# A change to a kernel

A Trainium2 kernel in Tile for eight cores. Each change is traced through the code before it is run; then its result is given, and at the end why.

## The inputs

From the reference program:

~~~python
kernel_name = 'mk_recurrent_d1_jaxref_r8_1aa4d4'
_drawn_inputs = setup_float32
def setup_float32(seed: int=0):
    np.random.seed(seed)
    _w = jnp.asarray
    def _L0_attn_setup():
        import jax, jax.numpy as jnp
        import numpy as np
        DIM = 128
        DIM_HEADS = 128
        HEADS = 8
        DHEAD = DIM_HEADS // HEADS
        EPS = 1e-06
        def _l2norm(t, axis=-1):
            n = jnp.sqrt(jnp.sum(t * t, axis=axis, keepdims=True))
            return t / jnp.maximum(n, 1e-12)
        key = jax.random.key(0)
        k1, k2, k3 = jax.random.split(key, 3)
        x = jax.random.normal(k1, (8, 512, DIM), dtype=jnp.float32)
        norm_weight = jnp.ones((DIM,), dtype=jnp.float32)
        w_qkv = jax.random.normal(k2, (3 * DIM_HEADS, DIM), dtype=jnp.float32) * (1.0 / np.sqrt(DIM))
        temperature = jnp.zeros((HEADS, 1, 1), dtype=jnp.float32)
        w_out = jax.random.normal(k3, (DIM, DIM_HEADS), dtype=jnp.float32) * (1.0 / np.sqrt(DIM_HEADS))
        return {'x': x, 'norm_weight': norm_weight, 'w_qkv': w_qkv, 'temperature': temperature, 'w_out': w_out}
    _L0_attn_in = _L0_attn_setup()
    def _L0_ffn_setup():
        import jax, jax.numpy as jnp
        import numpy as np
        B, S, D, E, F = (2, 256, 128, 8, 512)
        key = jax.random.key(0)
        ks = jax.random.split(key, 4)
        return {'hidden_states': jax.random.normal(ks[0], (B, S, D), dtype=jnp.float32), 'Wr': jax.random.normal(ks[1], (D, E), dtype=jnp.float32) * (1.0 / np.sqrt(D)), 'W1': jax.random.normal(ks[2], (E, D, F), dtype=jnp.float32) * (1.0 / np.sqrt(D)), 'b1': jnp.zeros((E, F), dtype=jnp.float32), 'W2': jax.random.normal(ks[3], (E, F, D), dtype=jnp.float32) * (1.0 / np.sqrt(F)), 'b2': jnp.zeros((E, D), dtype=jnp.float32)}
    _L0_ffn_in = _L0_ffn_setup()
    _d = {'L0_attn_x': _L0_attn_in['x'], 'L0_attn_norm_weight': _L0_attn_in['norm_weight'], 'L0_attn_w_qkv': _L0_attn_in['w_qkv'], 'L0_attn_temperature': _L0_attn_in['temperature'], 'L0_attn_w_out': _L0_attn_in['w_out'], 'L0_ffn_Wr': _L0_ffn_in['Wr'], 'L0_ffn_W1': _L0_ffn_in['W1'], 'L0_ffn_b1': _L0_ffn_in['b1'], 'L0_ffn_W2': _L0_ffn_in['W2'], 'L0_ffn_b2': _L0_ffn_in['b2']}
    _x0 = _d['L0_attn_x']
    _d['L0_attn_x'] = jax.random.normal(jax.random.fold_in(jax.random.key(0), 1), (2, 1024, 128), dtype=_x0.dtype)
    del _x0
    return _d
def setup_float32(seed=0):
    import zlib
    import numpy as np
    out = dict(_drawn_inputs(seed))
    spreads = {'L0_attn_norm_weight': (1.0, 0.6),
     'L0_attn_temperature': (0.0, 2.0),
     'L0_ffn_b1': (0.0, 0.8),
     'L0_ffn_b2': (0.0, 0.8)}
    factors = {}
    for name, (base, spread) in spreads.items():
        noise = np.random.default_rng([zlib.crc32(name.encode()), seed]).standard_normal(out[name].shape)
        drawn = base * np.exp(spread * noise) if base else spread * noise
        out[name] = jnp.asarray(drawn.astype(out[name].dtype))
    for name, factor in factors.items():
        out[name] = (out[name] * factor).astype(out[name].dtype)
    return out
def setup_inputs():
    return {k: jnp.asarray(v).astype(jnp.bfloat16) for k, v in setup_float32(0).items()}
~~~

## The kernel

This version passes the check below.

~~~python
from concourse import bass, mybir
F32 = mybir.dt.float32
BF = mybir.dt.bfloat16
ACT = mybir.ActivationFunctionType
ALU = mybir.AluOpType
AX = mybir.AxisListType
NE, FF, D = 8, 512, 128
def input_shard_spec():
    return {"L0_attn_x": ("core_a", ("core_b", "hbm"), None)}
def kernel(tc, ins, outs):
    nc = tc.nc
    x, out = ins["L0_attn_x"], outs[0]
    wr, w1, w2 = ins["L0_ffn_Wr"], ins["L0_ffn_W1"], ins["L0_ffn_W2"]
    b1, b2 = ins["L0_ffn_b1"], ins["L0_ffn_b2"]
    wqkv, wout = ins["L0_attn_w_qkv"], ins["L0_attn_w_out"]
    nw, temp = ins["L0_attn_norm_weight"], ins["L0_attn_temperature"]
    with (
        tc.sbuf_pool(name="cst", bufs=1) as cst,
        tc.sbuf_pool(name="wk", bufs=1) as wk,
        tc.sbuf_pool(name="hp", bufs=3) as hp,
        tc.psum_pool(name="ph", bufs=4) as php,
        tc.psum_pool(name="po", bufs=2) as pop,
        tc.psum_pool(name="pm", bufs=2) as pmp,
    ):
        pid = nc.vector.partition_id()
        bsel = nc.vector.snap(pid - pid % 4).with_bounds(min_val=0, max_val=4)
        def mm(o, l, r, **k):
            k.setdefault("start", True)
            k.setdefault("stop", True)
            nc.tensor.matmul(o, lhsT=l, rhs=r, **k)
        x_sb = cst.tile([128, 2, D], BF, name="x_sb")
        nc.sync.dma_start(out=x_sb[:], in_=x.rearrange("o (p j) d -> p (o j) d", j=2))
        w1_sb = [cst.tile([128, FF], BF, name=f"w1_{e}") for e in range(NE)]
        w2_sb = [cst.tile([128, 4, D], BF, name=f"w2_{e}") for e in range(NE)]
        for e in range(NE):
            nc.sync.dma_start(out=w1_sb[e][:], in_=w1[e])
            nc.sync.dma_start(out=w2_sb[e][:], in_=w2[e].rearrange("(p c) d -> p c d", c=4))
        wr_sb = cst.tile([128, NE], BF, name="wr_sb")
        b1r = cst.tile([NE, FF], BF, name="b1r")
        wq_sb = cst.tile([128, 3, D], BF, name="wq_sb")
        wo_sb = cst.tile([128, D], BF, name="wo_sb")
        b2r = cst.tile([NE, D], BF, name="b2r")
        nw_sb = cst.tile([128, 1], BF, name="nw_sb")
        tp_sb = cst.tile([8, 1], BF, name="tp_sb")
        nc.scalar.dma_start(out=wr_sb[:], in_=wr[:, :])
        nc.scalar.dma_start(out=b1r[:], in_=b1[:, :])
        nc.scalar.dma_start(out=wq_sb[:], in_=wqkv.rearrange("(t p) c -> p t c", p=128))
        nc.scalar.dma_start(out=wo_sb[:], in_=wout[:, :])
        nc.gpsimd.dma_start(out=b2r[:], in_=b2[:, :])
        nc.gpsimd.dma_start(out=nw_sb[:], in_=nw.rearrange("(p o) -> p o", o=1))
        nc.gpsimd.dma_start(out=tp_sb[:], in_=temp[:, :, 0])
        ident = cst.tile([128, 128], BF, name="ident")
        nc.gpsimd.memset(ident[:], 1.0)
        nc.gpsimd.affine_select(out=ident[:], in_=ident[:], compare_op=ALU.is_equal, fill=0.0, base=0,
                                pattern=[[-1, 128]], channel_multiplier=1)
        identf = cst.tile([128, 128], F32, name="identf")
        nc.gpsimd.tensor_copy(identf[:], ident[:])
        ones = cst.tile([128, 128], BF, name="ones")
        nc.gpsimd.memset(ones[:], 1.0)
        onesf = cst.tile([128, 1], F32, name="onesf")
        nc.gpsimd.memset(onesf[:], 1.0)
        ev = cst.tile([128, 2], F32, name="ev")
        nc.gpsimd.memset(ev[:], -0.5)
        ee = cst.tile([128, 1], F32, name="ee")
        nc.gpsimd.memset(ee[:], 2.718281828459045)
        blk = cst.tile([128, 8, 16], F32, name="blk")
        nc.gpsimd.memset(blk[:], 0.0)
        nc.gpsimd.affine_select(out=blk[:], in_=blk[:], compare_op=ALU.is_ge, fill=-1e30, base=0,
                                pattern=[[-16, 8], [0, 16]], channel_multiplier=1)
        nc.gpsimd.affine_select(out=blk[:], in_=blk[:], compare_op=ALU.is_ge, fill=-1e30, base=15,
                                pattern=[[16, 8], [0, 16]], channel_multiplier=-1)
        e8 = cst.tile([8, 8, 16], F32, name="e8")
        nc.gpsimd.memset(e8[:], 1.0)
        nc.gpsimd.affine_select(out=e8[:], in_=e8[:], compare_op=ALU.is_equal, fill=0.0, base=0,
                                pattern=[[-1, 8], [0, 16]], channel_multiplier=1)
        io8i = cst.tile([128, NE], mybir.dt.int32, name="io8i")
        nc.gpsimd.iota(io8i[:], pattern=[[1, NE]], base=0, channel_multiplier=0)
        io8 = cst.tile([128, NE], F32, name="io8")
        nc.gpsimd.tensor_copy(io8[:], io8i[:])
        st = wk.tile([128, 2, 6], F32, name="st")
        mv = wk.tile([128, 2, 2], F32, name="mv")
        for j in range(2):
            nc.vector.bn_stats(st[:, j, :], x_sb[:, j, :])
            nc.vector.bn_aggr(mv[:, j, :], st[:, j, :])
        mean, var = mv[:, :, 0], mv[:, :, 1]
        uw = wk.tile([128, 2, 2], F32, name="uw")
        nc.vector.tensor_scalar(uw[:, 0, :], var, 1.0, 1e-5, ALU.mult, ALU.add)
        nc.vector.tensor_scalar(uw[:, 1, :], var, 1.0 + 1e-6, 1e-11, ALU.mult, ALU.add)
        sd = wk.tile([128, 2, 2], F32, name="sd")
        nc.scalar.activation(sd[:], uw[:], ACT.Sqrt)
        rs = wk.tile([128, 2, 2], F32, name="rs")
        nc.vector.reciprocal(rs[:], sd[:])
        rstd = rs[:, 0, :]
        qt = wk.tile([128, 2], F32, name="qt")
        nc.vector.tensor_mul(qt[:], rs[:, 1, :], sd[:, 0, :])
        xn = wk.tile([128, 2, D], BF, name="xn")
        for j in range(2):
            nc.vector.tensor_scalar(xn[:, j, :], x_sb[:, j, :], mv[:, j, 0:1], rs[:, 0, j:j + 1], ALU.subtract, ALU.mult)
        xnT = wk.tile([128, 256], BF, name="xnT")
        p = pmp.tile([128, 256], BF, name="p_xnT", tag="pm")
        for j in range(2):
            nc.tensor.transpose(p[:, j * 128:(j + 1) * 128], xn[:, j, :], ident[:])
        nc.vector.tensor_copy(xnT[:], p[:])
        b1T = cst.tile([128, 4, NE], F32, name="b1T")
        p = pmp.tile([128, 4, NE], BF, name="p_b1", tag="pm")
        for c in range(4):
            nc.tensor.transpose(p[:, c, :], b1r[:, c::4], ident[:NE, :NE])
        nc.vector.tensor_copy(b1T[:], p[:])
        xr = wk.tile([128, 2, D], BF, name="xr")
        for j in range(2):
            nc.vector.tensor_scalar(xr[:, j, :], xn[:, j, :], qt[:, j:j + 1], None, ALU.mult)
        pg = pmp.tile([128, 128], F32, name="p_g", tag="pm")
        for j in range(2):
            mm(pg[:], xr[:, j, :], xr[:, j, :], start=j == 0, stop=j == 1)
        gm = wk.tile([128, 128], BF, name="gm")
        nc.vector.tensor_copy(gm[:], pg[:])
        gall = wk.tile([128, 8, 128], BF, name="gall")
        with tc.collective(replica_groups=[list(range(8))], shared_outs=[gall[:]], sems=1) as cc:
            inc = cc.remote_dma_broadcast_einops(gall[:], gm[:], remote_sem=cc.sems[0], repeat="R p f -> S p R f")
            cc.wait_inc(cc.sems[0], inc, acquire=[gall[:]])
        xT = wk.tile([128, 256], BF, name="xT")
        p = pmp.tile([128, 256], BF, name="p_xT", tag="pm")
        for j in range(2):
            nc.tensor.transpose(p[:, j * 128:(j + 1) * 128], x_sb[:, j, :], ident[:])
        nc.vector.tensor_copy(xT[:], p[:])
        pl = pmp.tile([128, 3, NE], F32, name="p_l", tag="pm")
        for j in range(2):
            mm(pl[:, j, :], xT[:, j * 128:(j + 1) * 128], wr_sb[:])
        mm(pl[:, 2, :], ones[:], wr_sb[:])
        lg = wk.tile([128, 3, NE], F32, name="lg")
        nc.vector.tensor_copy(lg[:], pl[:])
        nmean = wk.tile([128, 2], F32, name="nmean")
        nc.vector.tensor_scalar(nmean[:], mean, -1.0, None, ALU.mult)
        lc = wk.tile([128, 2, NE], F32, name="lc")
        for j in range(2):
            nc.vector.scalar_tensor_tensor(lc[:, j, :], lg[:, 2, :], nmean[:, j:j + 1], lg[:, j, :], ALU.mult, ALU.add)
        mx = wk.tile([128, 2, 8], F32, name="mx")
        ix = wk.tile([128, 2, 8], mybir.dt.uint32, name="ix")
        for j in range(2):
            nc.vector.max_with_indices(mx[:, j, :], ix[:, j, :], lc[:, j, :])
        ixf = wk.tile([128, 2], F32, name="ixf")
        nc.vector.tensor_copy(ixf[:], ix[:, :, 0])
        mask = wk.tile([128, 2, NE], F32, name="mask")
        maskb = wk.tile([128, 2, NE], BF, name="maskb")
        for j in range(2):
            nc.vector.tensor_scalar(mask[:, j, :], io8[:], ixf[:, j:j + 1], None, ALU.is_equal)
        nc.vector.tensor_copy(maskb[:], mask[:])
        ly = wk.tile([128, 2, NE], F32, name="ly")
        for j in range(2):
            nc.vector.tensor_scalar(ly[:, j, :], lc[:, j, :], mx[:, j, 0:1], rs[:, 0, j:j + 1], ALU.subtract, ALU.mult)
        th = wk.tile([128, 2, NE], F32, name="th")
        nc.scalar.activation(th[:], ly[:], ACT.Tanh, scale=0.5)
        dn = wk.tile([128, 2, NE], F32, name="dn")
        nc.vector.tensor_scalar(dn[:], th[:], -1.0, 1.0, ALU.mult, ALU.add)
        nc.vector.reciprocal(dn[:], dn[:])
        ex = wk.tile([128, 2, NE], F32, name="ex")
        nc.vector.scalar_tensor_tensor(ex[:], th[:], 1.0, dn[:], ALU.add, ALU.mult)
        pm = wk.tile([128, 2], F32, name="pm")
        nc.vector.reduce_sum(pm[:], ex[:], axis=AX.X)
        nc.vector.reciprocal(pm[:], pm[:])
        pmh = wk.tile([128, 2], F32, name="pmh")
        nc.vector.tensor_scalar(pmh[:], pm[:], 0.5, None, ALU.mult)
        pq = wk.tile([128, 2], F32, name="pq")
        nc.vector.tensor_mul(pq[:], pmh[:], qt[:])
        p = pmp.tile([NE, 256], BF, name="p_mT", tag="pm")
        for j in range(2):
            nc.tensor.transpose(p[:, j * 128:(j + 1) * 128], maskb[:, j, :], ident[:])
        maskT = wk.tile([NE, 256], BF, name="maskT")
        nc.vector.tensor_copy(maskT[:], p[:])
        pb = pmp.tile([128, 2, D], F32, name="p_b2", tag="pm")
        for j in range(2):
            mm(pb[:, j, :], maskT[:, j * 128:(j + 1) * 128], b2r[:])
        acc = wk.tile([128, 2, D], F32, name="acc")
        nc.vector.tensor_copy(acc[:], pb[:])
        hts = {}
        def up(e):
            ht = hp.tile([128, 4, 256], BF, name="ht")
            hts[e] = ht
            for half in range(2):
                ph = php.tile([128, 2, 256], F32, name="ph")
                for k in range(2):
                    mm(ph[:, k, :], w1_sb[e][:, half * 2 + k::4], xnT[:])
                for k in range(2):
                    c = half * 2 + k
                    nc.scalar.activation(ht[:, c, :], ph[:, k, :], ACT.Gelu, bias=b1T[:, c, e:e + 1])
        def down(e):
            po = pop.tile([128, 2, D], F32, name="po")
            for j in range(2):
                for c in range(4):
                    mm(po[:, j, :], hts[e][:, c, j * 128:(j + 1) * 128], w2_sb[e][:, c, :], start=c == 0, stop=c == 3)
            for j in range(2):
                nc.vector.scalar_tensor_tensor(acc[:, j, :], po[:, j, :], mask[:, j, e:e + 1], acc[:, j, :], ALU.mult, ALU.add)
        def attention():
            wT = cst.tile([128, 3, D], BF, name="wT")
            p = pmp.tile([128, 3, D], BF, name="p_wT", tag="pm")
            nwf = cst.tile([128, 1], F32, name="nwf")
            nc.vector.tensor_copy(nwf[:], nw_sb[:])
            nc.tensor.transpose(p[:, 0, :], wq_sb[:, 0, :], ident[:])
            nc.tensor.transpose(p[:, 1, :], wq_sb[:, 1, :], ident[:])
            nc.tensor.transpose(p[:, 2, :], wo_sb[:], ident[:])
            nc.vector.tensor_scalar(wT[:, 0:2, :], p[:, 0:2, :], nwf[:], None, ALU.mult)
            nc.vector.tensor_copy(wT[:, 2, :], p[:, 2, :])
            tpf = cst.tile([8, 1], F32, name="tpf")
            nc.gpsimd.tensor_copy(tpf[:], tp_sb[:])
            et8 = cst.tile([8, 1], F32, name="et8")
            nc.gpsimd.tensor_tensor(et8[:], ee[:8, :], tpf[:], ALU.pow)
            pe = pmp.tile([128, 1], F32, name="p_e", tag="pm")
            mm(pe[:], e8[:].rearrange("p a b -> p (a b)"), et8[:])
            et = cst.tile([128, 1], F32, name="et")
            nc.vector.tensor_copy(et[:], pe[:])
            yield
            gs = wk.tile([128, 128], BF, name="gs")
            g2 = wk.tile([128, 2, 128], F32, name="g2")
            nc.vector.tensor_add(g2[:], gall[:, bass.ds(bsel, 2), :], gall[:, bass.ds(bsel + 2, 2), :])
            nc.vector.tensor_add(gs[:], g2[:, 0, :], g2[:, 1, :])
            pa = pmp.tile([128, 256], F32, name="p_a", tag="pm")
            mm(pa[:], gs[:], wT[:, 0:2, :].rearrange("p a b -> p (a b)"))
            a = wk.tile([128, 2, D], F32, name="a")
            nc.vector.tensor_copy(a[:], pa[:])
            wTf = wk.tile([128, 2, D], F32, name="wTf")
            nc.gpsimd.tensor_copy(wTf[:], wT[:, 0:2, :])
            yield
            pr = wk.tile([128, 2, D], F32, name="pr")
            nc.vector.tensor_mul(pr[:], a[:], wT[:, 0:2, :])
            pn = pmp.tile([128, 2], F32, name="p_n", tag="pm")
            for k in range(2):
                mm(pn[:, k:k + 1], pr[:, k, :], onesf[:])
            n2 = wk.tile([128, 2], F32, name="n2")
            nc.vector.tensor_scalar(n2[:], pn[:], 1e-24, None, ALU.max)
            rn = wk.tile([128, 2], F32, name="rn")
            nc.gpsimd.tensor_tensor(rn[:], n2[:], ev[:], ALU.pow)
            rq = wk.tile([128, 1], F32, name="rq")
            nc.gpsimd.tensor_mul(rq[:], rn[:, 0:1], et[:])
            ps = pmp.tile([128, 128], F32, name="p_s", tag="pm")
            mm(ps[:], wTf[:, 1, :], a[:, 0, :])
            s_t = wk.tile([128, 128], F32, name="s_t")
            nc.vector.tensor_scalar(s_t[:], ps[:], rn[:, 1:2], None, ALU.mult)
            yield
            ps2 = pmp.tile([128, 128], F32, name="p_s2", tag="pm")
            nc.tensor.transpose(ps2[:], s_t[:], identf[:])
            sim = wk.tile([128, 128], F32, name="sim")
            nc.vector.scalar_tensor_tensor(sim[:], ps2[:], rq[:], blk[:].rearrange("p a b -> p (a b)"), ALU.mult, ALU.add)
            smx = wk.tile([128, 1], F32, name="smx")
            nc.vector.reduce_max(smx[:], sim[:], axis=AX.X)
            bs = wk.tile([128, 1], F32, name="bs")
            nc.vector.tensor_scalar(bs[:], smx[:], -0.5, None, ALU.mult)
            tt = wk.tile([128, 128], F32, name="tt")
            nc.scalar.activation(tt[:], sim[:], ACT.Tanh, scale=0.5, bias=bs[:])
            dd = wk.tile([128, 128], F32, name="dd")
            nc.vector.tensor_scalar(dd[:], tt[:], -1.0, 1.0, ALU.mult, ALU.add)
            nc.vector.reciprocal(dd[:], dd[:])
            ex2 = wk.tile([128, 128], F32, name="ex2")
            sm = wk.tile([128, 1], F32, name="sm")
            nc.vector.scalar_tensor_tensor(ex2[:], tt[:], 1.0, dd[:], ALU.add, ALU.mult, accum_out=sm[:])
            nc.vector.reciprocal(sm[:], sm[:])
            at = wk.tile([128, 128], BF, name="at")
            nc.vector.tensor_scalar(at[:], ex2[:], sm[:], None, ALU.mult)
            yield
            p1 = pmp.tile([128, 128], F32, name="p_t1", tag="pm")
            mm(p1[:], at[:], wT[:, 2, :])
            t1 = wk.tile([128, 128], BF, name="t1")
            nc.vector.tensor_copy(t1[:], p1[:])
            p2 = pmp.tile([128, 128], F32, name="p_mt", tag="pm")
            mm(p2[:], wq_sb[:, 2, :], t1[:])
            mt = wk.tile([128, 128], BF, name="mt")
            nc.vector.tensor_scalar(mt[:], p2[:], nwf[:], None, ALU.mult)
            yield
            p3 = pmp.tile([128, 2, D], F32, name="p_so", tag="pm")
            sc = wk.tile([128, 2, D], F32, name="sc")
            for j in range(2):
                mm(p3[:, j, :], xnT[:, j * 128:(j + 1) * 128], mt[:])
                nc.vector.tensor_scalar(sc[:, j, :], p3[:, j, :], pq[:, j:j + 1], None, ALU.mult)
            hts["sc"] = sc
            yield
        att = attention()
        next(att)
        up(0)
        for e in range(NE):
            if e + 1 < NE:
                up(e + 1)
            down(e)
            if e >= 2:
                next(att, None)
        sc = hts["sc"]
        tz = wk.tile([128, 2, D], F32, name="tz")
        g = wk.tile([128, 2, D], F32, name="g")
        o = wk.tile([128, 2, D], BF, name="o")
        for j in range(2):
            nc.scalar.activation(tz[:, j, :], acc[:, j, :], ACT.Tanh, scale=pmh[:, j:j + 1])
            nc.vector.scalar_tensor_tensor(g[:, j, :], tz[:, j, :], 1.0, acc[:, j, :], ALU.add, ALU.mult)
            nc.vector.tensor_mul(g[:, j, :], g[:, j, :], sc[:, j, :])
            nc.vector.tensor_add(o[:, j, :], g[:, j, :], x_sb[:, j, :])
        every = wk.tile([128, 8, 2 * D], BF, name="every")
        with tc.collective(replica_groups=[list(range(8))], shared_outs=[every[:]], sems=1) as cc:
            inc = cc.remote_dma_broadcast_einops(every[:], o[:].rearrange("p j d -> p (j d)"), remote_sem=cc.sems[0],
                                                 repeat="R p f -> S p R f")
            cc.wait_inc(cc.sems[0], inc, acquire=[every[:]])
        of = out.rearrange("b t d -> (b t d)").rearrange("(r p f) -> p r f", r=8, p=128)
        nc.sync.dma_start(out=of[:, 0:4, :], in_=every[:, 0:4, :])
        nc.scalar.dma_start(out=of[:, 4:8, :], in_=every[:, 4:8, :])
~~~

## The check

Each version is built for the chip and then run in the instruction-level simulator with its race detector on. The run must end, and the outputs must be finite and agree with the reference within bounds. A version can fail by a data race, a semaphore race, a deadlock, NaN or inf, wrong values, a read of memory that it has not written, or a refusal by the build. The simulator fills memory that was never written with NaN and refuses most reads of bytes that still belong to an earlier tile. Tile gives a tile its slot at its first write; tiles of one tag take their slots in the order in which the code first writes them, while other ready work may be reordered; a deadlock over slots is found when the kernel is built.

## Change 1, to the kernel above

~~~diff
--- before.py
+++ after.py
@@ -1,10 +1,14 @@
 from concourse import bass, mybir
+from concourse.libnrt import get_dma_mask_from_physical, logical_to_physical_core_id, PhysicalAddress
 F32 = mybir.dt.float32
+F16 = mybir.dt.float16
 BF = mybir.dt.bfloat16
+I32 = mybir.dt.int32
 ACT = mybir.ActivationFunctionType
 ALU = mybir.AluOpType
 AX = mybir.AxisListType
-NE, FF, D = 8, 512, 128
+NE, FF, D, C = 8, 512, 128, 64
+NS = NE * C
 def input_shard_spec():
     return {"L0_attn_x": ("core_a", ("core_b", "hbm"), None)}
 def kernel(tc, ins, outs):
@@ -17,141 +21,201 @@
     with (
         tc.sbuf_pool(name="cst", bufs=1) as cst,
         tc.sbuf_pool(name="wk", bufs=1) as wk,
-        tc.sbuf_pool(name="hp", bufs=3) as hp,
         tc.psum_pool(name="ph", bufs=4) as php,
-        tc.psum_pool(name="po", bufs=2) as pop,
-        tc.psum_pool(name="pm", bufs=2) as pmp,
+        tc.psum_pool(name="po", bufs=1) as pop,
+        tc.psum_pool(name="pm", bufs=3) as pmp,
     ):
-        pid = nc.vector.partition_id()
-        bsel = nc.vector.snap(pid - pid % 4).with_bounds(min_val=0, max_val=4)
         def mm(o, l, r, **k):
             k.setdefault("start", True)
             k.setdefault("stop", True)
             nc.tensor.matmul(o, lhsT=l, rhs=r, **k)
         x_sb = cst.tile([128, 2, D], BF, name="x_sb")
         nc.sync.dma_start(out=x_sb[:], in_=x.rearrange("o (p j) d -> p (o j) d", j=2))
-        w1_sb = [cst.tile([128, FF], BF, name=f"w1_{e}") for e in range(NE)]
-        w2_sb = [cst.tile([128, 4, D], BF, name=f"w2_{e}") for e in range(NE)]
-        for e in range(NE):
-            nc.sync.dma_start(out=w1_sb[e][:], in_=w1[e])
-            nc.sync.dma_start(out=w2_sb[e][:], in_=w2[e].rearrange("(p c) d -> p c d", c=4))
         wr_sb = cst.tile([128, NE], BF, name="wr_sb")
-        b1r = cst.tile([NE, FF], BF, name="b1r")
         wq_sb = cst.tile([128, 3, D], BF, name="wq_sb")
         wo_sb = cst.tile([128, D], BF, name="wo_sb")
+        b1r = cst.tile([NE, FF], BF, name="b1r")
         b2r = cst.tile([NE, D], BF, name="b2r")
         nw_sb = cst.tile([128, 1], BF, name="nw_sb")
         tp_sb = cst.tile([8, 1], BF, name="tp_sb")
         nc.scalar.dma_start(out=wr_sb[:], in_=wr[:, :])
-        nc.scalar.dma_start(out=b1r[:], in_=b1[:, :])
         nc.scalar.dma_start(out=wq_sb[:], in_=wqkv.rearrange("(t p) c -> p t c", p=128))
-        nc.scalar.dma_start(out=wo_sb[:], in_=wout[:, :])
-        nc.gpsimd.dma_start(out=b2r[:], in_=b2[:, :])
+        w1_sb = [cst.tile([128, FF], BF, name=f"w1_{e}") for e in range(NE)]
+        w2_sb = [cst.tile([128, 4, D], BF, name=f"w2_{e}") for e in range(NE)]
+        nc.sync.dma_start(out=w1_sb[0][:], in_=w1[0])
+        nc.sync.dma_start(out=b1r[:], in_=b1[:, :])
+        for e in range(1, NE):
+            nc.sync.dma_start(out=w1_sb[e][:], in_=w1[e])
+        nc.sync.dma_start(out=wo_sb[:], in_=wout[:, :])
+        for e in range(NE):
+            nc.sync.dma_start(out=w2_sb[e][:], in_=w2[e].rearrange("(p c) d -> p c d", c=4))
         nc.gpsimd.dma_start(out=nw_sb[:], in_=nw.rearrange("(p o) -> p o", o=1))
-        nc.gpsimd.dma_start(out=tp_sb[:], in_=temp[:, :, 0])
+        pid = nc.vector.partition_id()
+        bsel = nc.vector.snap(pid - pid % 4).with_bounds(min_val=0, max_val=4)
         ident = cst.tile([128, 128], BF, name="ident")
-        nc.gpsimd.memset(ident[:], 1.0)
+        ones = cst.tile([128, 128], BF, name="ones")
+        tri = cst.tile([128, 128], BF, name="tri")
+        blk = cst.tile([128, 8, 16], F32, name="blk")
+        rsel = cst.tile([128, 16], F32, name="rsel")
+        rs8 = cst.tile([128, 8, 16], F32, name="rs8")
+        e8 = cst.tile([8, 8, 16], F32, name="e8")
+        ebc = cst.tile([8, NE, C], BF, name="ebc")
+        base = cst.tile([1, 2, NE], BF, name="base")
+        ion = cst.tile([128, NS], F16, name="ion")
+        ioi = cst.tile([128, NS], I32, name="ioi")
+        onesf = cst.tile([128, 1], BF, name="onesf")
+        ev = cst.tile([128, 4], F32, name="ev")
+        ee = cst.tile([128, 1], F32, name="ee")
+        nc.vector.memset(ident[:], 1.0)
+        nc.vector.memset(ones[:], 1.0)
+        nc.vector.memset(tri[:], 1.0)
+        nc.vector.memset(ev[:], -0.5)
+        nc.vector.memset(ee[:], 2.718281828459045)
+        nc.vector.memset(blk[:], 1.0)
+        nc.vector.memset(rs8[:], 1.0)
+        nc.vector.memset(ebc[:], 1.0)
+        nc.vector.memset(e8[:], 1.0)
+        warm = cst.tile([1, 1], F32, name="warm")
+        nc.scalar.activation(warm[:], ev[0:1, 0:1], ACT.Gelu)
         nc.gpsimd.affine_select(out=ident[:], in_=ident[:], compare_op=ALU.is_equal, fill=0.0, base=0,
                                 pattern=[[-1, 128]], channel_multiplier=1)
-        identf = cst.tile([128, 128], F32, name="identf")
-        nc.gpsimd.tensor_copy(identf[:], ident[:])
-        ones = cst.tile([128, 128], BF, name="ones")
-        nc.gpsimd.memset(ones[:], 1.0)
-        onesf = cst.tile([128, 1], F32, name="onesf")
-        nc.gpsimd.memset(onesf[:], 1.0)
-        ev = cst.tile([128, 2], F32, name="ev")
-        nc.gpsimd.memset(ev[:], -0.5)
-        ee = cst.tile([128, 1], F32, name="ee")
-        nc.gpsimd.memset(ee[:], 2.718281828459045)
-        blk = cst.tile([128, 8, 16], F32, name="blk")
-        nc.gpsimd.memset(blk[:], 0.0)
-        nc.gpsimd.affine_select(out=blk[:], in_=blk[:], compare_op=ALU.is_ge, fill=-1e30, base=0,
-                                pattern=[[-16, 8], [0, 16]], channel_multiplier=1)
-        nc.gpsimd.affine_select(out=blk[:], in_=blk[:], compare_op=ALU.is_ge, fill=-1e30, base=15,
-                                pattern=[[16, 8], [0, 16]], channel_multiplier=-1)
-        e8 = cst.tile([8, 8, 16], F32, name="e8")
-        nc.gpsimd.memset(e8[:], 1.0)
-        nc.gpsimd.affine_select(out=e8[:], in_=e8[:], compare_op=ALU.is_equal, fill=0.0, base=0,
-                                pattern=[[-1, 8], [0, 16]], channel_multiplier=1)
-        io8i = cst.tile([128, NE], mybir.dt.int32, name="io8i")
-        nc.gpsimd.iota(io8i[:], pattern=[[1, NE]], base=0, channel_multiplier=0)
-        io8 = cst.tile([128, NE], F32, name="io8")
-        nc.gpsimd.tensor_copy(io8[:], io8i[:])
+        nc.gpsimd.affine_select(out=tri[:], in_=tri[:], compare_op=ALU.is_ge, fill=0.0, base=-1,
+                                pattern=[[1, 128]], channel_multiplier=-1)
+        nc.gpsimd.iota(ioi[0:1, 0:16], pattern=[[0, 2], [C, NE]], base=0, channel_multiplier=0)
+        nc.gpsimd.tensor_copy(base[:].rearrange("p a b -> p (a b)"), ioi[0:1, 0:16])
+        nc.gpsimd.iota(ioi[:], pattern=[[1, NS]], base=0, channel_multiplier=0)
+        nc.vector.tensor_copy(ion[:], ioi[:])
+        nc.gpsimd.affine_select(out=ebc[:], in_=ebc[:], compare_op=ALU.is_equal, fill=0.0, base=0,
+                                pattern=[[-1, NE], [0, C]], channel_multiplier=1)
+        nc.gpsimd.dma_start(out=b2r[:], in_=b2[:, :])
+        nc.gpsimd.dma_start(out=tp_sb[:], in_=temp[:, :, 0])
         st = wk.tile([128, 2, 6], F32, name="st")
         mv = wk.tile([128, 2, 2], F32, name="mv")
         for j in range(2):
             nc.vector.bn_stats(st[:, j, :], x_sb[:, j, :])
+        for j in range(2):
             nc.vector.bn_aggr(mv[:, j, :], st[:, j, :])
         mean, var = mv[:, :, 0], mv[:, :, 1]
+        xc = wk.tile([128, 2, D], BF, name="xc")
+        for j in range(2):
+            nc.vector.tensor_scalar(xc[:, j, :], x_sb[:, j, :], mv[:, j, 0:1], None, ALU.subtract)
         uw = wk.tile([128, 2, 2], F32, name="uw")
-        nc.vector.tensor_scalar(uw[:, 0, :], var, 1.0, 1e-5, ALU.mult, ALU.add)
-        nc.vector.tensor_scalar(uw[:, 1, :], var, 1.0 + 1e-6, 1e-11, ALU.mult, ALU.add)
-        sd = wk.tile([128, 2, 2], F32, name="sd")
-        nc.scalar.activation(sd[:], uw[:], ACT.Sqrt)
+        nc.gpsimd.tensor_scalar(uw[:, 0, :], var, 1.0, 1e-5, ALU.mult, ALU.add)
+        nc.gpsimd.tensor_scalar(uw[:, 1, :], var, 1.0 + 1e-6, 1e-11, ALU.mult, ALU.add)
         rs = wk.tile([128, 2, 2], F32, name="rs")
-        nc.vector.reciprocal(rs[:], sd[:])
-        rstd = rs[:, 0, :]
-        qt = wk.tile([128, 2], F32, name="qt")
-        nc.vector.tensor_mul(qt[:], rs[:, 1, :], sd[:, 0, :])
-        xn = wk.tile([128, 2, D], BF, name="xn")
-        for j in range(2):
-            nc.vector.tensor_scalar(xn[:, j, :], x_sb[:, j, :], mv[:, j, 0:1], rs[:, 0, j:j + 1], ALU.subtract, ALU.mult)
-        xnT = wk.tile([128, 256], BF, name="xnT")
-        p = pmp.tile([128, 256], BF, name="p_xnT", tag="pm")
-        for j in range(2):
-            nc.tensor.transpose(p[:, j * 128:(j + 1) * 128], xn[:, j, :], ident[:])
-        nc.vector.tensor_copy(xnT[:], p[:])
-        b1T = cst.tile([128, 4, NE], F32, name="b1T")
-        p = pmp.tile([128, 4, NE], BF, name="p_b1", tag="pm")
-        for c in range(4):
-            nc.tensor.transpose(p[:, c, :], b1r[:, c::4], ident[:NE, :NE])
-        nc.vector.tensor_copy(b1T[:], p[:])
-        xr = wk.tile([128, 2, D], BF, name="xr")
-        for j in range(2):
-            nc.vector.tensor_scalar(xr[:, j, :], xn[:, j, :], qt[:, j:j + 1], None, ALU.mult)
-        pg = pmp.tile([128, 128], F32, name="p_g", tag="pm")
-        for j in range(2):
-            mm(pg[:], xr[:, j, :], xr[:, j, :], start=j == 0, stop=j == 1)
-        gm = wk.tile([128, 128], BF, name="gm")
-        nc.vector.tensor_copy(gm[:], pg[:])
-        gall = wk.tile([128, 8, 128], BF, name="gall")
-        with tc.collective(replica_groups=[list(range(8))], shared_outs=[gall[:]], sems=1) as cc:
-            inc = cc.remote_dma_broadcast_einops(gall[:], gm[:], remote_sem=cc.sems[0], repeat="R p f -> S p R f")
-            cc.wait_inc(cc.sems[0], inc, acquire=[gall[:]])
+        nc.gpsimd.tensor_tensor(rs[:].rearrange("p a b -> p (a b)"), uw[:].rearrange("p a b -> p (a b)"), ev[:], ALU.pow)
         xT = wk.tile([128, 256], BF, name="xT")
         p = pmp.tile([128, 256], BF, name="p_xT", tag="pm")
         for j in range(2):
             nc.tensor.transpose(p[:, j * 128:(j + 1) * 128], x_sb[:, j, :], ident[:])
-        nc.vector.tensor_copy(xT[:], p[:])
-        pl = pmp.tile([128, 3, NE], F32, name="p_l", tag="pm")
+        nc.scalar.copy(xT[:], p[:])
+        pw = pmp.tile([128, NE], F32, name="p_w", tag="pm")
+        mm(pw[:], ones[:], wr_sb[:])
+        nsw = wk.tile([128, NE], F32, name="nsw")
+        nc.scalar.mul(nsw[:], pw[:], -1.0)
+        pl = pmp.tile([128, 2, NE], F32, name="p_l", tag="pm")
         for j in range(2):
             mm(pl[:, j, :], xT[:, j * 128:(j + 1) * 128], wr_sb[:])
-        mm(pl[:, 2, :], ones[:], wr_sb[:])
-        lg = wk.tile([128, 3, NE], F32, name="lg")
-        nc.vector.tensor_copy(lg[:], pl[:])
-        nmean = wk.tile([128, 2], F32, name="nmean")
-        nc.vector.tensor_scalar(nmean[:], mean, -1.0, None, ALU.mult)
         lc = wk.tile([128, 2, NE], F32, name="lc")
         for j in range(2):
-            nc.vector.scalar_tensor_tensor(lc[:, j, :], lg[:, 2, :], nmean[:, j:j + 1], lg[:, j, :], ALU.mult, ALU.add)
-        mx = wk.tile([128, 2, 8], F32, name="mx")
-        ix = wk.tile([128, 2, 8], mybir.dt.uint32, name="ix")
-        for j in range(2):
-            nc.vector.max_with_indices(mx[:, j, :], ix[:, j, :], lc[:, j, :])
-        ixf = wk.tile([128, 2], F32, name="ixf")
-        nc.vector.tensor_copy(ixf[:], ix[:, :, 0])
-        mask = wk.tile([128, 2, NE], F32, name="mask")
-        maskb = wk.tile([128, 2, NE], BF, name="maskb")
-        for j in range(2):
-            nc.vector.tensor_scalar(mask[:, j, :], io8[:], ixf[:, j:j + 1], None, ALU.is_equal)
-        nc.vector.tensor_copy(maskb[:], mask[:])
+            nc.vector.scalar_tensor_tensor(lc[:, j, :], nsw[:], mv[:, j, 0:1], pl[:, j, :], ALU.mult, ALU.add)
+        mx = wk.tile([128, 2, 1], F32, name="mx")
+        nc.vector.reduce_max(mx[:, :, 0], lc[:], axis=AX.X)
+        mask = wk.tile([128, 2, NE], BF, name="mask")
+        nc.vector.tensor_tensor(mask[:], lc[:], mx[:].broadcast_to([128, 2, NE]), ALU.is_equal)
+        pp = pmp.tile([128, 2, NE], F32, name="p_p", tag="pm")
+        mm(pp[:], ones[0:1, :], base[:], stop=False)
+        mm(pp[:], tri[:], mask[:], start=False, stop=False)
+        mm(pp[:, 1, :], ones[:], mask[:, 0, :], start=False)
+        sl8 = wk.tile([128, 2, NE], F32, name="sl8")
+        nc.vector.tensor_tensor(sl8[:], pp[:], mask[:], ALU.mult)
+        slot = wk.tile([128, 2], F32, name="slot")
+        nc.vector.reduce_sum(slot[:], sl8[:], axis=AX.X)
+        oh = wk.tile([128, 2, NS], BF, name="oh")
+        for j in range(2):
+            nc.vector.tensor_scalar(oh[:, j, :], ion[:], slot[:, j:j + 1], None, ALU.is_equal)
+        nmr = wk.tile([128, 2], F32, name="nmr")
+        nc.gpsimd.tensor_tensor(nmr[:], mean, rs[:, 0, :], ALU.mult)
+        nc.gpsimd.tensor_scalar(nmr[:], nmr[:], -1.0, None, ALU.mult)
+        xn = wk.tile([128, 2, D], BF, name="xn")
+        for j in range(2):
+            nc.scalar.activation(xn[:, j, :], x_sb[:, j, :], ACT.Identity, bias=nmr[:, j:j + 1], scale=rs[:, 0, j:j + 1])
+        nwf = cst.tile([128, 1], F32, name="nwf")
+        nc.gpsimd.tensor_copy(nwf[:], nw_sb[:])
+        wT = cst.tile([128, 3, D], BF, name="wT")
+        p = pmp.tile([128, 3, D], BF, name="p_wT", tag="pm")
+        for t in range(3):
+            nc.tensor.transpose(p[:, t, :], wq_sb[:, t, :], ident[:])
+        nc.scalar.mul(wT[:], p[:], nwf[:])
+        xcT = wk.tile([128, 256], BF, name="xcT")
+        p = pmp.tile([128, 256], BF, name="p_xcT", tag="pm")
+        for j in range(2):
+            nc.tensor.transpose(p[:, j * 128:(j + 1) * 128], xc[:, j, :], ident[:])
+        nc.scalar.copy(xcT[:], p[:])
+        pqk = pmp.tile([128, 2, 2, D], F32, name="p_qk", tag="pm")
+        qk = wk.tile([128, 2, 2, D], BF, name="qk")
+        for j in range(2):
+            mm(pqk[:, j, :, :], xcT[:, j * 128:(j + 1) * 128], wT[:, 0:2, :])
+        nc.scalar.mul(qk[:, 0, :, :], pqk[:, 0, :, :], rs[:, 1, 0:1])
+        nc.vector.tensor_scalar(qk[:, 1, :, :], pqk[:, 1, :, :], rs[:, 1, 1:2], None, ALU.mult)
+        nc.gpsimd.affine_select(out=blk[:], in_=blk[:], compare_op=ALU.is_ge, fill=0.0, base=0,
+                                pattern=[[-16, 8], [0, 16]], channel_multiplier=1)
+        nc.gpsimd.affine_select(out=blk[:], in_=blk[:], compare_op=ALU.is_ge, fill=0.0, base=15,
+                                pattern=[[16, 8], [0, 16]], channel_multiplier=-1)
+        sq = wk.tile([128, 2, 2, D], BF, name="sq")
+        nc.vector.tensor_mul(sq[:], qk[:], qk[:])
+        ps = pmp.tile([128, 130], F32, name="p_s", tag="pm")
+        for j in range(2):
+            mm(ps[:, 0:128], qk[:, j, 0, :], qk[:, j, 1, :], start=j == 0, stop=j == 1)
+        for t in range(2):
+            for j in range(2):
+                mm(ps[:, 128 + t:129 + t], sq[:, j, t, :], ones[:, 0:1], start=j == 0, stop=j == 1)
+        pay = wk.tile([128, 18], F32, name="pay")
+        sb = wk.tile([128, 8, 16], F32, name="sb")
+        nc.vector.tensor_tensor(sb[:], ps[:, 0:128].rearrange("p (a b) -> p a b", a=8), blk[:], ALU.mult)
+        nc.vector.tensor_copy(pay[:, 16:18], ps[:, 128:130])
+        nc.vector.reduce_sum(pay[:, 0:16], sb[:].rearrange("p a b -> p b a"), axis=AX.X)
+        gall = wk.tile([128, 8, 18], F32, name="gall")
+        with tc.collective(replica_groups=[list(range(8))], shared_outs=[gall[:]], sems=1) as cc:
+            inc = cc.remote_dma_broadcast_einops(gall[:], pay[:], remote_sem=cc.sems[0], repeat="R p f -> S p R f")
+            cc.wait_inc(cc.sems[0], inc, acquire=[gall[:]])
+        ph = [php.tile([128, NS], F32, name=f"ph{c}", tag="ph") for c in range(4)]
+        for c in range(4):
+            mm(ph[c][:], b1r[:, c::4], ebc[:], stop=False)
+        psel = pmp.tile([128, NS], F32, name="p_sel", tag="pm")
+        for j in range(2):
+            mm(psel[:], xn[:, j, :], oh[:, j, :], start=j == 0, stop=j == 1)
+        xs = wk.tile([128, NS], BF, name="xs")
+        nc.scalar.copy(xs[:, 0:256], psel[:, 0:256])
+        nc.vector.tensor_copy(xs[:, 256:512], psel[:, 256:512])
+        ht = wk.tile([128, 4, NS], BF, name="ht")
+        for c in range(4):
+            for e in range(NE):
+                s = slice(e * C, e * C + C)
+                mm(ph[c][:, s], w1_sb[e][:, c::4], xs[:, s], start=False, stop=e == NE - 1)
+            nc.scalar.activation(ht[:, c, :], ph[c][:], ACT.Gelu)
+        poh = pmp.tile([128, 4, 2, 128], BF, name="p_oh", tag="pm")
+        for k in range(4):
+            for j in range(2):
+                nc.tensor.transpose(poh[:, k, j, :], oh[:, j, k * 128:(k + 1) * 128], ident[:])
+        oht = wk.tile([128, 4, 2, 128], BF, name="oht")
+        nc.scalar.copy(oht[:, 0:2], poh[:, 0:2])
+        nc.scalar.copy(oht[:, 2:4], poh[:, 2:4])
+        pv = pmp.tile([128, 256], F32, name="p_v", tag="pm")
+        mm(pv[:], wT[:, 2, :], xcT[:])
+        vT = wk.tile([128, 256], BF, name="vT")
+        nc.vector.tensor_copy(vT[:], pv[:])
+        woT = cst.tile([128, D], BF, name="woT")
+        p = pmp.tile([128, D], BF, name="p_wo", tag="pm")
+        nc.tensor.transpose(p[:], wo_sb[:], ident[:])
+        nc.vector.tensor_copy(woT[:], p[:])
         ly = wk.tile([128, 2, NE], F32, name="ly")
         for j in range(2):
-            nc.vector.tensor_scalar(ly[:, j, :], lc[:, j, :], mx[:, j, 0:1], rs[:, 0, j:j + 1], ALU.subtract, ALU.mult)
+            nc.gpsimd.tensor_scalar(ly[:, j, :], lc[:, j, :], mx[:, j, :], rs[:, 0, j:j + 1], ALU.subtract, ALU.mult)
         th = wk.tile([128, 2, NE], F32, name="th")
         nc.scalar.activation(th[:], ly[:], ACT.Tanh, scale=0.5)
         dn = wk.tile([128, 2, NE], F32, name="dn")
-        nc.vector.tensor_scalar(dn[:], th[:], -1.0, 1.0, ALU.mult, ALU.add)
+        nc.gpsimd.tensor_scalar(dn[:], th[:], -1.0, 1.0, ALU.mult, ALU.add)
         nc.vector.reciprocal(dn[:], dn[:])
         ex = wk.tile([128, 2, NE], F32, name="ex")
         nc.vector.scalar_tensor_tensor(ex[:], th[:], 1.0, dn[:], ALU.add, ALU.mult)
@@ -159,142 +223,103 @@
         nc.vector.reduce_sum(pm[:], ex[:], axis=AX.X)
         nc.vector.reciprocal(pm[:], pm[:])
         pmh = wk.tile([128, 2], F32, name="pmh")
-        nc.vector.tensor_scalar(pmh[:], pm[:], 0.5, None, ALU.mult)
+        nc.gpsimd.tensor_scalar(pmh[:], pm[:], 0.5, None, ALU.mult)
         pq = wk.tile([128, 2], F32, name="pq")
-        nc.vector.tensor_mul(pq[:], pmh[:], qt[:])
-        p = pmp.tile([NE, 256], BF, name="p_mT", tag="pm")
-        for j in range(2):
-            nc.tensor.transpose(p[:, j * 128:(j + 1) * 128], maskb[:, j, :], ident[:])
-        maskT = wk.tile([NE, 256], BF, name="maskT")
-        nc.vector.tensor_copy(maskT[:], p[:])
-        pb = pmp.tile([128, 2, D], F32, name="p_b2", tag="pm")
-        for j in range(2):
-            mm(pb[:, j, :], maskT[:, j * 128:(j + 1) * 128], b2r[:])
-        acc = wk.tile([128, 2, D], F32, name="acc")
-        nc.vector.tensor_copy(acc[:], pb[:])
-        hts = {}
-        def up(e):
-            ht = hp.tile([128, 4, 256], BF, name="ht")
-            hts[e] = ht
-            for half in range(2):
-                ph = php.tile([128, 2, 256], F32, name="ph")
-                for k in range(2):
-                    mm(ph[:, k, :], w1_sb[e][:, half * 2 + k::4], xnT[:])
-                for k in range(2):
-                    c = half * 2 + k
-                    nc.scalar.activation(ht[:, c, :], ph[:, k, :], ACT.Gelu, bias=b1T[:, c, e:e + 1])
-        def down(e):
-            po = pop.tile([128, 2, D], F32, name="po")
-            for j in range(2):
+        nc.gpsimd.tensor_mul(pq[:], pmh[:], rs[:, 1, :])
+        nc.gpsimd.affine_select(out=e8[:], in_=e8[:], compare_op=ALU.is_equal, fill=0.0, base=0,
+                                pattern=[[-1, 8], [0, 16]], channel_multiplier=1)
+        nc.gpsimd.affine_select(out=rs8[:], in_=rs8[:], compare_op=ALU.is_equal, fill=0.0, base=0,
+                                pattern=[[-16, 8], [-1, 16]], channel_multiplier=1)
+        nc.vector.reduce_sum(rsel[:], rs8[:].rearrange("p a b -> p b a"), axis=AX.X)
+        tpf = cst.tile([8, 1], F32, name="tpf")
+        nc.gpsimd.tensor_copy(tpf[:], tp_sb[:])
+        et8 = cst.tile([8, 1], F32, name="et8")
+        nc.gpsimd.tensor_tensor(et8[:], ee[:8, :], tpf[:], ALU.pow)
+        pe = pmp.tile([128, 1], F32, name="p_e", tag="pm")
+        mm(pe[:], e8[:].rearrange("p a b -> p (a b)"), et8[:])
+        et = cst.tile([128, 1], F32, name="et")
+        nc.vector.tensor_copy(et[:], pe[:])
+        gs = wk.tile([128, 18], F32, name="gs")
+        nc.vector.reduce_sum(gs[:], gall[:, bass.ds(bsel, 4), :].rearrange("p r f -> p f r"), axis=AX.X)
+        n2 = wk.tile([128, 2], F32, name="n2")
+        nc.vector.tensor_scalar(n2[:], gs[:, 16:18], 1e-24, None, ALU.max)
+        rn = wk.tile([128, 2], F32, name="rn")
+        nc.gpsimd.tensor_tensor(rn[:], n2[:], ev[:, 0:2], ALU.pow)
+        rk = wk.tile([128, 16], F32, name="rk")
+        nc.vector.tensor_scalar(rk[:], rsel[:], rn[:, 1:2], None, ALU.mult)
+        sqt = wk.tile([128, 16], F32, name="sqt")
+        nc.vector.tensor_scalar(sqt[:], gs[:, 0:16], rn[:, 0:1], et[:], ALU.mult, ALU.mult)
+        pk = pmp.tile([128, 16], F32, name="p_k", tag="pm")
+        mm(pk[:], blk[:].rearrange("p a b -> p (a b)"), rk[:])
+        sim = wk.tile([128, 16], F32, name="sim")
+        nc.vector.tensor_mul(sim[:], sqt[:], pk[:])
+        smx = wk.tile([128, 1], F32, name="smx")
+        nc.vector.reduce_max(smx[:], sim[:], axis=AX.X)
+        sd = wk.tile([128, 16], F32, name="sd")
+        nc.vector.tensor_scalar(sd[:], sim[:], smx[:], None, ALU.subtract)
+        tt = wk.tile([128, 16], F32, name="tt")
+        nc.scalar.activation(tt[:], sd[:], ACT.Tanh, scale=0.5)
+        dd = wk.tile([128, 16], F32, name="dd")
+        nc.vector.tensor_scalar(dd[:], tt[:], -1.0, 1.0, ALU.mult, ALU.add)
+        nc.vector.reciprocal(dd[:], dd[:])
+        ex2 = wk.tile([128, 1, 16], F32, name="ex2")
+        sm = wk.tile([128, 1], F32, name="sm")
+        nc.vector.scalar_tensor_tensor(ex2[:, 0, :], tt[:], 1.0, dd[:], ALU.add, ALU.mult, accum_out=sm[:])
+        nc.vector.reciprocal(sm[:], sm[:])
+        at = wk.tile([128, 8, 16], BF, name="at")
+        nc.vector.scalar_tensor_tensor(at[:], blk[:], sm[:], ex2[:].broadcast_to([128, 8, 16]), ALU.mult, ALU.mult)
+        p1 = pmp.tile([128, 128], F32, name="p_t1", tag="pm")
+        mm(p1[:], at[:].rearrange("p a b -> p (a b)"), woT[:])
+        t1 = wk.tile([128, 128], BF, name="t1")
+        nc.vector.tensor_copy(t1[:], p1[:])
+        p3 = pmp.tile([128, 2, D], F32, name="p_so", tag="pm")
+        for j in range(2):
+            mm(p3[:, j, :], vT[:, j * 128:(j + 1) * 128], t1[:])
+        so = wk.tile([128, 2, D], F32, name="so")
+        for j in range(2):
+            nc.vector.tensor_scalar(so[:, j, :], p3[:, j, :], pq[:, j:j + 1], None, ALU.mult)
+        po = pop.tile([128, 4, D], F32, name="po")
+        acc = pmp.tile([128, 2, D], F32, name="acc", tag="pm")
+        y = wk.tile([128, 4, D], BF, name="y")
+        for k in range(4):
+            mm(po[:, k, :], ebc[:].rearrange("p a b -> p (a b)")[:, k * 128:(k + 1) * 128], b2r[:], stop=False)
+            for h in range(2):
+                e = 2 * k + h
                 for c in range(4):
-                    mm(po[:, j, :], hts[e][:, c, j * 128:(j + 1) * 128], w2_sb[e][:, c, :], start=c == 0, stop=c == 3)
-            for j in range(2):
-                nc.vector.scalar_tensor_tensor(acc[:, j, :], po[:, j, :], mask[:, j, e:e + 1], acc[:, j, :], ALU.mult, ALU.add)
-        def attention():
-            wT = cst.tile([128, 3, D], BF, name="wT")
-            p = pmp.tile([128, 3, D], BF, name="p_wT", tag="pm")
-            nwf = cst.tile([128, 1], F32, name="nwf")
-            nc.vector.tensor_copy(nwf[:], nw_sb[:])
-            nc.tensor.transpose(p[:, 0, :], wq_sb[:, 0, :], ident[:])
-            nc.tensor.transpose(p[:, 1, :], wq_sb[:, 1, :], ident[:])
-            nc.tensor.transpose(p[:, 2, :], wo_sb[:], ident[:])
-            nc.vector.tensor_scalar(wT[:, 0:2, :], p[:, 0:2, :], nwf[:], None, ALU.mult)
-            nc.vector.tensor_copy(wT[:, 2, :], p[:, 2, :])
-            tpf = cst.tile([8, 1], F32, name="tpf")
-            nc.gpsimd.tensor_copy(tpf[:], tp_sb[:])
-            et8 = cst.tile([8, 1], F32, name="et8")
-            nc.gpsimd.tensor_tensor(et8[:], ee[:8, :], tpf[:], ALU.pow)
-            pe = pmp.tile([128, 1], F32, name="p_e", tag="pm")
-            mm(pe[:], e8[:].rearrange("p a b -> p (a b)"), et8[:])
-            et = cst.tile([128, 1], F32, name="et")
-            nc.vector.tensor_copy(et[:], pe[:])
-            yield
-            gs = wk.tile([128, 128], BF, name="gs")
-            g2 = wk.tile([128, 2, 128], F32, name="g2")
-            nc.vector.tensor_add(g2[:], gall[:, bass.ds(bsel, 2), :], gall[:, bass.ds(bsel + 2, 2), :])
-            nc.vector.tensor_add(gs[:], g2[:, 0, :], g2[:, 1, :])
-            pa = pmp.tile([128, 256], F32, name="p_a", tag="pm")
-            mm(pa[:], gs[:], wT[:, 0:2, :].rearrange("p a b -> p (a b)"))
-            a = wk.tile([128, 2, D], F32, name="a")
-            nc.vector.tensor_copy(a[:], pa[:])
-            wTf = wk.tile([128, 2, D], F32, name="wTf")
-            nc.gpsimd.tensor_copy(wTf[:], wT[:, 0:2, :])
-            yield
-            pr = wk.tile([128, 2, D], F32, name="pr")
-            nc.vector.tensor_mul(pr[:], a[:], wT[:, 0:2, :])
-            pn = pmp.tile([128, 2], F32, name="p_n", tag="pm")
-            for k in range(2):
-                mm(pn[:, k:k + 1], pr[:, k, :], onesf[:])
-            n2 = wk.tile([128, 2], F32, name="n2")
-            nc.vector.tensor_scalar(n2[:], pn[:], 1e-24, None, ALU.max)
-            rn = wk.tile([128, 2], F32, name="rn")
-            nc.gpsimd.tensor_tensor(rn[:], n2[:], ev[:], ALU.pow)
-            rq = wk.tile([128, 1], F32, name="rq")
-            nc.gpsimd.tensor_mul(rq[:], rn[:, 0:1], et[:])
-            ps = pmp.tile([128, 128], F32, name="p_s", tag="pm")
-            mm(ps[:], wTf[:, 1, :], a[:, 0, :])
-            s_t = wk.tile([128, 128], F32, name="s_t")
-            nc.vector.tensor_scalar(s_t[:], ps[:], rn[:, 1:2], None, ALU.mult)
-            yield
-            ps2 = pmp.tile([128, 128], F32, name="p_s2", tag="pm")
-            nc.tensor.transpose(ps2[:], s_t[:], identf[:])
-            sim = wk.tile([128, 128], F32, name="sim")
-            nc.vector.scalar_tensor_tensor(sim[:], ps2[:], rq[:], blk[:].rearrange("p a b -> p (a b)"), ALU.mult, ALU.add)
-            smx = wk.tile([128, 1], F32, name="smx")
-            nc.vector.reduce_max(smx[:], sim[:], axis=AX.X)
-            bs = wk.tile([128, 1], F32, name="bs")
-            nc.vector.tensor_scalar(bs[:], smx[:], -0.5, None, ALU.mult)
-            tt = wk.tile([128, 128], F32, name="tt")
-            nc.scalar.activation(tt[:], sim[:], ACT.Tanh, scale=0.5, bias=bs[:])
-            dd = wk.tile([128, 128], F32, name="dd")
-            nc.vector.tensor_scalar(dd[:], tt[:], -1.0, 1.0, ALU.mult, ALU.add)
-            nc.vector.reciprocal(dd[:], dd[:])
-            ex2 = wk.tile([128, 128], F32, name="ex2")
-            sm = wk.tile([128, 1], F32, name="sm")
-            nc.vector.scalar_tensor_tensor(ex2[:], tt[:], 1.0, dd[:], ALU.add, ALU.mult, accum_out=sm[:])
-            nc.vector.reciprocal(sm[:], sm[:])
-            at = wk.tile([128, 128], BF, name="at")
-            nc.vector.tensor_scalar(at[:], ex2[:], sm[:], None, ALU.mult)
-            yield
-            p1 = pmp.tile([128, 128], F32, name="p_t1", tag="pm")
-            mm(p1[:], at[:], wT[:, 2, :])
-            t1 = wk.tile([128, 128], BF, name="t1")
-            nc.vector.tensor_copy(t1[:], p1[:])
-            p2 = pmp.tile([128, 128], F32, name="p_mt", tag="pm")
-            mm(p2[:], wq_sb[:, 2, :], t1[:])
-            mt = wk.tile([128, 128], BF, name="mt")
-            nc.vector.tensor_scalar(mt[:], p2[:], nwf[:], None, ALU.mult)
-            yield
-            p3 = pmp.tile([128, 2, D], F32, name="p_so", tag="pm")
-            sc = wk.tile([128, 2, D], F32, name="sc")
-            for j in range(2):
-                mm(p3[:, j, :], xnT[:, j * 128:(j + 1) * 128], mt[:])
-                nc.vector.tensor_scalar(sc[:, j, :], p3[:, j, :], pq[:, j:j + 1], None, ALU.mult)
-            hts["sc"] = sc
-            yield
-        att = attention()
-        next(att)
-        up(0)
-        for e in range(NE):
-            if e + 1 < NE:
-                up(e + 1)
-            down(e)
-            if e >= 2:
-                next(att, None)
-        sc = hts["sc"]
+                    mm(po[h * 64:h * 64 + 64, k, :], ht[:, c, e * C:e * C + C], w2_sb[e][:, c, :], start=False, stop=c == 3)
+            if k < 3:
+                nc.scalar.copy(y[:, k, :], po[:, k, :])
+            else:
+                nc.vector.tensor_copy(y[:, k, :], po[:, k, :])
+        for j in range(2):
+            for k in range(4):
+                mm(acc[:, j, :], oht[:, k, j, :], y[:, k, :], start=k == 0, stop=k == 3)
         tz = wk.tile([128, 2, D], F32, name="tz")
         g = wk.tile([128, 2, D], F32, name="g")
         o = wk.tile([128, 2, D], BF, name="o")
         for j in range(2):
             nc.scalar.activation(tz[:, j, :], acc[:, j, :], ACT.Tanh, scale=pmh[:, j:j + 1])
-            nc.vector.scalar_tensor_tensor(g[:, j, :], tz[:, j, :], 1.0, acc[:, j, :], ALU.add, ALU.mult)
-            nc.vector.tensor_mul(g[:, j, :], g[:, j, :], sc[:, j, :])
+            nc.vector.tensor_mul(g[:, j, :], acc[:, j, :], so[:, j, :])
+        for j in range(2):
+            nc.vector.scalar_tensor_tensor(g[:, j, :], tz[:, j, :], 1.0, g[:, j, :], ALU.add, ALU.mult)
             nc.vector.tensor_add(o[:, j, :], g[:, j, :], x_sb[:, j, :])
         every = wk.tile([128, 8, 2 * D], BF, name="every")
+        of = o[:].rearrange("p j d -> p (j d)")
+        ov = out.rearrange("b t d -> (b t d)").rearrange("(r p f) -> p r f", r=8, p=128)
+        nc.sync.dma_start(out=ov[:, 0, :], in_=of)
         with tc.collective(replica_groups=[list(range(8))], shared_outs=[every[:]], sems=1) as cc:
-            inc = cc.remote_dma_broadcast_einops(every[:], o[:].rearrange("p j d -> p (j d)"), remote_sem=cc.sems[0],
-                                                 repeat="R p f -> S p R f")
-            cc.wait_inc(cc.sems[0], inc, acquire=[every[:]])
-        of = out.rearrange("b t d -> (b t d)").rearrange("(r p f) -> p r f", r=8, p=128)
-        nc.sync.dma_start(out=of[:, 0:4, :], in_=every[:, 0:4, :])
-        nc.scalar.dma_start(out=of[:, 4:8, :], in_=every[:, 4:8, :])
+            for arm in tc.SwitchCoreId([mybir.EngineType.Pool], n=128):
+                lg = arm.logical
+                first, r = lg - lg % 8, lg % 8
+                pd = logical_to_physical_core_id(first, arm.node_id_4, trn_type="TRN2")
+                if r:
+                    pa = PhysicalAddress.from_phys(pd, node_id=arm.node_id_4)
+                    cc.remote_dma(every[:, r, :], of, remote_sem=cc.sems[0], pid=pa.pnc, routing_id=pa.rid,
+                                  dma_engine_mask=get_dma_mask_from_physical(int(arm) % 128, pd))
+                else:
+                    cc.wait_entry_barrier(synchronizes=[every[:]])
+                    n = sum(bin(get_dma_mask_from_physical(
+                        logical_to_physical_core_id(first + q, arm.node_id_4, trn_type="TRN2"), pd)).count("1") for q in range(1, 8))
+                    cc.wait_inc(cc.sems[0], n, acquire=[every[:]])
+        nc.sync.dma_start(out=ov[:, 1:4, :], in_=every[:, 1:4, :])
+        nc.scalar.dma_start(out=ov[:, 4:8, :], in_=every[:, 4:8, :])
~~~

### Trace

1. Hunks, in order.
- Header: libnrt imports, F16, I32, C = 64, NS = 512.
- Pools: hp removed. PSUM is ph 4, po 1, pm 3.
- Loads: reordered across sync, scalar and gpsimd; partition_id moves later.
- Constants: vector memsets, new `tri`, `rsel`, `rs8`, `ebc`, `base`, `ion`. `blk` becomes 0/1.
- Norm: Sqrt is replaced by gpsimd pow; `xc` is added.
- Router: equality mask, `pp`, `slot`, one-hot `oh`.
- Attention: q and k are formed per token. Payload `pay` is [128,18] F32 and `gall` is [128,8,18].
- FFN: dispatched into 512 slots over ph0..3, with `oht` and `po` for the combine.
- Tail: `of` goes directly to `ov[:,0,:]`, then a hand-written gather into `every` on core r = 0, then two output DMAs.

2. PSUM banks: 4 + 1 + 3 = 8, exactly the partition's 8. The largest pm tiles are `pqk` at 2*2*128*4 = 2048 bytes, `psel` at 512*4 = 2048 and `poh` at 4*2*128*2 = 2048. Each fits one bank.

3. Slot order of tag pm: p_xT, p_w, p_l, p_p, p_wT, p_xcT, p_qk, p_s, p_sel, p_oh, p_v, p_wo, p_e, p_k, p_t1, p_so, acc. Does any tile need one that is first written three or more places later? p_l is last read by `lc`, which needs only p_w's copy. p_oh is read by two scalar copies. acc takes the slot of p_wo/p_t1's rotation, all of which are read before it. The ph tiles are separate, and `po` uses its own pool. No cycle forms.

4. Norm. rs[:,0] = (var + 1e-5)^-0.5 and rs[:,1] = (var(1+1e-6) + 1e-11)^-0.5. The old `qt` was rs1*sd0, so xn*qt = xc*rs1. The new code scales `qk` by rs[:,1] and sets pq = pmh*rs[:,1] over xcT. This agrees. `ev` is [128,4], matching the flattened `uw`.

5. Slots. `tri` keeps col - p - 1 >= 0, so lhsT=tri gives the count of p < m, an exclusive prefix. `base` is 0, 64, .., 448, exact in bf16. The first matmul into `pp` starts the group over all 16 columns; `tri` adds to both j; `ones` times mask j=0 adds to columns of j=1 with start=False, and those bits are set. Token 0 of expert 0 gets slot 0; the first j=1 token of expert 3 gets 192 + count. `ion` in fp16 is exact up to 511 and `slot` is fp32.

6. Does capacity 64 overflow? A core holds 256 tokens over 8 experts, mean 32 and spread about 5.3 from chance. x is drawn unskewed and Wr is scaled by 1/sqrt(D), so expert norms vary by some 6 percent. Reaching 65 is six deviations away; even with norm variation it is very unlikely. A tie of two maxima in `lc` would double a mask; fp32 sums make that rare too. The counts cannot be formed exactly here.

7. Dispatch. psel = xn^T oh is [feature, slot], an exact selection because each column has at most one 1. Empty columns are 0, hence finite. All slots of `psel` are written by N=512 matmuls.

8. ph[c]: the bias matmul has K=8, `b1r[:, c::4]` by `ebc`, start=True over all 512 columns. Then e = 0 writes 0:64, e = 3 writes 192:256, e = 7 writes 448:512, all start=False. By the Trainium skill's PSUM page a matmul without first_mm adds where the bit is set; the bias matmul set all columns. Hidden index 4p + c matches w2's "(p c)". Only the last expert carries stop, but last_mm has no effect on the bits by that page.

9. po: for k = 0, the b2 matmul starts on columns 0:128, then h = 0 writes partitions 0..63 and h = 1 partitions 64..127. Offsets 0 and 64 are legal column positions. For k = 1, start clears the whole bank's bits. Does k = 0 still need them? Its last c = 3 matmul precedes in PE program order, and data stays. The same holds for k = 3. The scalar copy of po[:,0] shares a bank with PE's k = 1 writes; same-tensor bank accesses by two engines are serialised. The combine uses row h*64+i of block k, slot k*128+h*64+i, e = 2k+h, consistent with `oht`.

10. `ps`: columns 0:128 group, then 128, then 129, each finished before the next start. Bits clear, data remains. No interleaving.

11. Attention algebra. S[q,k] = sum over tokens. `sb` times blk, summed over a, gives [q, b] for k channel 16*head + b. `rsel` is 1 at c%16 == b. pk[i,b] = sum_c blk[c,i] rk[c,b] picks rn of the right k channel. gs sums gall[bsel:bsel+4], bsel 0 or 4, within 8. Softmax uses sd <= 0, so 1 - tanh is at least 1, no division by zero. `at` is [q, k] block diagonal, t1 = at^T woT, p3 = vT^T t1. vT carries nw through wT[:,2], which the scalar.mul now scales; formerly nwf was applied on `mt`. Equal.

12. Operand legality. GpSimd touches only SBUF, among others uw, rs, nmr, ly, dn, pmh, pq, n2, rn, ioi. Vector instructions with PSUM have one PSUM tensor each: (nsw, pl), (pp, mask), (ps, blk), (sim: sqt, pk), (acc, so). Pointer scalars in pairs are both fp32. Matmul dtypes pair up: blk/rk F32, e8/et8 F32, the rest bf16. `onesf` is declared, never written, never read.

13. `ioi` is written as [0:1,0:16], copied to `base`, then rewritten whole. These are tracked accesses on a tile, so the overwrite is held for the copy. `blk`'s affine_selects come in text before `sb`, `ebc`'s before ph, and `e8`/`rs8` before p_e/rsel. All are written before being read.

14. Tail. Receiver r = 0: entry barrier, then wait for n = sum of popcounts of seven masks. Each sender q uses the mask from its own physical id to `pd`, the same function the receiver evaluates. The slot is every[:, r, :] and r = 0's own chunk goes straight to ov[:,0]. Each sender has one DMA. If each engine in the mask posts one increment, the total is exactly n, so all chunks have landed. The body of `cc.remote_dma` is not printed; whether it awaits the entry barrier before sending is not visible.

15. What do cores 1..7 do with `every`? No core sends to them, yet `nc.sync.dma_start(out=ov[:, 1:4, :], in_=every[:, 1:4, :])` is outside the switch. On those cores `every` was never written, so NaN bytes are copied to their own `out`. The passing version had all eight cores write the whole of `out`, so each core has its own copy. Is the copy on cores 1..7 looked at? The printed lines do not say which core's output is compared, nor whether a plain DMA of fill bytes is refused. Core 0's output is complete: ov[:,0] from `o`, 1:4 and 4:8 from received chunks after the wait.

16. Do the ov[:,0] DMA and the later ones overlap? Indices 0, 1:4 and 4:8 are disjoint.

17. Weighing. Compute, banks and semaphore counts close. The riskiest access is the read of `every` on cores 1..7, which shows up as G or E only if those cores are judged; for core 0 it closes with `cc.wait_inc(cc.sems[0], n, acquire=[every[:]])`. The gather to core 0 is coherent with a result taken from the first core, so a pass is the likelier forecast, with G next.

Verdict before the run: it passes the check (chance of passing: 66 in 100).

### Result

The version read memory that it had not written, or went out of bounds.

~~~text
concourse.bass_interp.WorkerFailure: Worker process crashed during simulation: 2 (exit code 1), 3 (exit code 1), 4 (exit code 1), 5 (exit code 1), 6 (exit code 1), 7 (exit code 1), 8 (exit code 1)
Worker 2 raised RuntimeError: Attempt to read data for sbuf tensor every_482 (id: 101) accessed memory that's uninitialized
(The other workers' errors are in this exception's `raised`, and on stderr.)
~~~

## Trying a fix

Step 15 found it: workers 2 to 8 are its cores 1..7, and `every_482` is the tile their unconditional stores read. The repair must give every core all eight chunks; the kernel's earlier broadcast does so, and core 0's chunk then reaches `ov[:, 0, :]` everywhere.

~~~diff
--- before.py
+++ after.py
@@ -307,19 +307,7 @@
         of = o[:].rearrange("p j d -> p (j d)")
         ov = out.rearrange("b t d -> (b t d)").rearrange("(r p f) -> p r f", r=8, p=128)
-        nc.sync.dma_start(out=ov[:, 0, :], in_=of)
         with tc.collective(replica_groups=[list(range(8))], shared_outs=[every[:]], sems=1) as cc:
-            for arm in tc.SwitchCoreId([mybir.EngineType.Pool], n=128):
-                lg = arm.logical
-                first, r = lg - lg % 8, lg % 8
-                pd = logical_to_physical_core_id(first, arm.node_id_4, trn_type="TRN2")
-                if r:
-                    pa = PhysicalAddress.from_phys(pd, node_id=arm.node_id_4)
-                    cc.remote_dma(every[:, r, :], of, remote_sem=cc.sems[0], pid=pa.pnc, routing_id=pa.rid,
-                                  dma_engine_mask=get_dma_mask_from_physical(int(arm) % 128, pd))
-                else:
-                    cc.wait_entry_barrier(synchronizes=[every[:]])
-                    n = sum(bin(get_dma_mask_from_physical(
-                        logical_to_physical_core_id(first + q, arm.node_id_4, trn_type="TRN2"), pd)).count("1") for q in range(1, 8))
-                    cc.wait_inc(cc.sems[0], n, acquire=[every[:]])
-        nc.sync.dma_start(out=ov[:, 1:4, :], in_=every[:, 1:4, :])
+            inc = cc.remote_dma_broadcast_einops(every[:], of, remote_sem=cc.sems[0], repeat="R p f -> S p R f")
+            cc.wait_inc(cc.sems[0], inc, acquire=[every[:]])
+        nc.sync.dma_start(out=ov[:, 0:4, :], in_=every[:, 0:4, :])
         nc.scalar.dma_start(out=ov[:, 4:8, :], in_=every[:, 4:8, :])
~~~

Each core pushes its 256 columns to slot R on all eight, and both stores wait for the count, so no core reads unwritten bytes of `every`. Shapes match the passing kernel's broadcast, and slices 0:4 and 4:8 cover `out` once. The remaining risk is a value fault in the new router, capacity of 64 or attention algebra, which the crash hid; the cores that failed had at least reached the tail. Chance of passing: 85 in 100.

The patched version passed the check.

The pass bears out that the unwritten `every` was the failure reported, and that the new router and attention hold in this check. It says nothing of the hand-written gather's own counts and ordering, since the patch removes that gather too. The patched version was not run on a chip. The patch cures it by giving up the gather to core 0, and the header's libnrt imports now serve nothing. "The repair must give every core all eight chunks" is too strong: stores kept to the receiver's arm would also read only written bytes, though that was not run.

## Why change 1 failed

The rule is the check's own: a version can fail by a read of memory that it has not written, on any core, whatever becomes of the bytes. The broadcast protected both stores before the change, as each core's reads waited for its own eight chunks.

On a chip the unrepaired copy would, by the code, move stale SBUF bytes into `out` (not run). Only the checker objects, as long as the receiver's output is the result.

The trace in hindsight. Step 15 had the exact access but left it hanging on which core's output is compared, and on "whether a plain DMA of fill bytes is refused". The check's text answers the second: a version can fail by "a read of memory that it has not written". "NaN bytes are copied" was also wrong, since the read itself is refused. Step 17 then weighed a certain failure as conditional.

Step 14 treats `cc.wait_inc` as a wait inside the arm. It only declares the count, and the later DMAs that read `every` are what wait.

Step 3 gives `acc` the wrong slot for a rotation. If the three slots are taken in turn, `acc` is the seventeenth tile and follows `p_k` (before it `p_v`, `p_s`, `p_wT`, `p_w`), not `p_wo` or `p_t1`. `p_k` is last read by `sim`, so the conclusion stands.

To carry over. When a broadcast to all cores becomes a gather to one, list for each core who writes the receive buffer, and look for reads of it left outside the receiver's arm: a read of unwritten bytes can fail this check even where its result is never compared.
